# Pacing of the indirect row scatter and gather on the Pool queue, with the pre-norm reciprocal root moved earlier among the gathers

A Trainium2 kernel in raw Bass, reviewed for correctness before it was run.

## The reference

~~~python
import numpy as np
import jax
import jax.numpy as jnp
def _softmax(x, axis=-1):
    return jax.nn.softmax(x, axis=axis)
def _gelu(x):
    return jax.nn.gelu(x, approximate=True)
def _silu(x):
    return jax.nn.silu(x)
def _sigmoid(x):
    return jax.nn.sigmoid(x)
def _layernorm(x, axis=-1, eps=1e-05):
    m = jnp.mean(x, axis=axis, keepdims=True)
    v = jnp.var(x, axis=axis, keepdims=True)
    return (x - m) / jnp.sqrt(v + eps)
def _scatter_add(tgt, idx, src, axis=0):
    return tgt.at[idx].add(src)
def _segment_sum(src, seg, n):
    return jax.ops.segment_sum(src, seg, n)
kernel_name = 'mk_conv_attn_hybrid_d2_conv_nchw512_r4_3dd836'
def setup_inputs(seed: int=0):
    np.random.seed(seed)
    _w = jnp.asarray
    def _rec_inputs():
        import jax
        import jax.numpy as jnp
        _gk = jax.random.key(seed)
        x = -0.0002928 + 1 * jax.random.normal(jax.random.fold_in(_gk, 1), (8, 128, 32, 32), jnp.float32)
        return x
    x = _rec_inputs()
    def _L0_conv_setup():
        import jax, jax.numpy as jnp
        import numpy as np
        import math
        B, C, H, W = (8, 128, 32, 32)
        NH = 8
        G = 32
        EPS = 1e-06
        def group_norm(x, gamma, beta, groups=G, eps=EPS):
            b, c, h, w = x.shape
            xr = x.reshape(b, groups, c // groups, h, w)
            mu = xr.mean(axis=(2, 3, 4), keepdims=True)
            var = xr.var(axis=(2, 3, 4), keepdims=True)
            xn = ((xr - mu) * jax.lax.rsqrt(var + eps)).reshape(b, c, h, w)
            return xn * gamma[None, :, None, None] + beta[None, :, None, None]
        def conv2d(x, w, b, pad):
            y = jax.lax.conv_general_dilated(x, w, window_strides=(1, 1), padding=[(pad, pad), (pad, pad)], dimension_numbers=('NCHW', 'OIHW', 'NCHW'))
            return y + b[None, :, None, None]
        key = jax.random.key(seed)
        ks = jax.random.split(key, 20)
        def n(k, shape, s=0.02):
            return jax.random.normal(k, shape, dtype=jnp.float32) * s
        f32 = jnp.float32
        return {'hidden_states': jax.random.normal(ks[0], (B, C, H, W), dtype=f32), 'pre_g': jnp.ones(C, f32), 'pre_b': jnp.zeros(C, f32), 'norm_g': jnp.ones(C, f32), 'norm_b': jnp.zeros(C, f32), 'post_g': jnp.ones(C, f32), 'post_b': jnp.zeros(C, f32), 'pos_emb': n(ks[1], (1, C, 32, 32)), 'wq': n(ks[2], (C, C)), 'wk': n(ks[3], (C, C)), 'wv': n(ks[4], (C, C)), 'wq0': n(ks[5], (C // 2, C)), 'wq1': n(ks[6], (C // 2, C)), 'wk0': n(ks[7], (C // 2, C)), 'wk1': n(ks[8], (C // 2, C)), 'wv0': n(ks[9], (C // 2, C)), 'wv1': n(ks[10], (C // 2, C)), 'sa_w1': n(ks[11], (C // 8, C, 1, 1)), 'sa_b1': jnp.zeros(C // 8, f32), 'sa_w2': n(ks[12], (C // 8, C // 8, 3, 3)), 'sa_b2': jnp.zeros(C // 8, f32), 'sa_w3': n(ks[13], (1, C // 8, 1, 1)), 'sa_b3': jnp.zeros(1, f32), 'ff_w1': n(ks[14], (C, 2 * C)), 'ff_b1': jnp.zeros(C, f32), 'ff_w2': n(ks[15], (C, C)), 'ff_b2': jnp.zeros(C, f32), 'out_w': n(ks[16], (C, C)), 'out_b': jnp.zeros(C, f32)}
    _L0_conv_all = _L0_conv_setup()
    _L0_conv_in = {k: v for k, v in _L0_conv_all.items() if k in ('pre_g', 'pre_b', 'norm_g', 'norm_b', 'post_g', 'post_b', 'pos_emb', 'wq', 'wk', 'wv', 'wq0', 'wq1', 'wk0', 'wk1', 'wv0', 'wv1', 'sa_w1', 'sa_b1', 'sa_w2', 'sa_b2', 'sa_w3', 'sa_b3', 'ff_w1', 'ff_b1', 'ff_w2', 'ff_b2', 'out_w', 'out_b')}
    del _L0_conv_all
    def _L1_attn_setup():
        import jax, jax.numpy as jnp
        import numpy as np
        NUM_HEADS = 8
        SCALE = 16 ** (-0.5)
        key = jax.random.key(seed)
        k1, k2 = jax.random.split(key)
        B, S, D = (4, 512, 128)
        x = jax.random.normal(k1, (B, S, D), dtype=jnp.float32)
        w_qkv = jax.random.normal(k2, (D, 3 * D), dtype=jnp.float32) * D ** (-0.5)
        return {'x': x, 'w_qkv': w_qkv}
    _L1_attn_all = _L1_attn_setup()
    _L1_attn_in = {k: v for k, v in _L1_attn_all.items() if k in ('w_qkv',)}
    del _L1_attn_all
    def _L1_ffn_setup():
        import jax, jax.numpy as jnp
        import numpy as np
        TOP_K = 2
        key = jax.random.key(seed)
        ks = jax.random.split(key, 4)
        B, S, D, H, E = (2, 1024, 128, 512, 8)
        scale_in = 1.0 / np.sqrt(D)
        scale_h = 1.0 / np.sqrt(H)
        return {'x': jax.random.normal(ks[0], (B, S, D), dtype=jnp.float32), 'gate_w': jax.random.normal(ks[1], (D, E), dtype=jnp.float32) * scale_in, 'gate_b': jnp.zeros((E,), dtype=jnp.float32), 'w1': jax.random.normal(ks[2], (E, D, H), dtype=jnp.float32) * scale_in, 'b1': jnp.zeros((E, H), dtype=jnp.float32), 'w2': jax.random.normal(ks[3], (E, H, D), dtype=jnp.float32) * scale_h, 'b2': jnp.zeros((E, D), dtype=jnp.float32)}
    _L1_ffn_all = _L1_ffn_setup()
    _L1_ffn_in = {k: v for k, v in _L1_ffn_all.items() if k in ('gate_w', 'gate_b', 'w1', 'b1', 'w2', 'b2')}
    del _L1_ffn_all
    return {'x': x, 'L0_conv_pre_g': _L0_conv_in['pre_g'], 'L0_conv_pre_b': _L0_conv_in['pre_b'], 'L0_conv_norm_g': _L0_conv_in['norm_g'], 'L0_conv_norm_b': _L0_conv_in['norm_b'], 'L0_conv_post_g': _L0_conv_in['post_g'], 'L0_conv_post_b': _L0_conv_in['post_b'], 'L0_conv_pos_emb': _L0_conv_in['pos_emb'], 'L0_conv_wq': _L0_conv_in['wq'], 'L0_conv_wk': _L0_conv_in['wk'], 'L0_conv_wv': _L0_conv_in['wv'], 'L0_conv_wq0': _L0_conv_in['wq0'], 'L0_conv_wq1': _L0_conv_in['wq1'], 'L0_conv_wk0': _L0_conv_in['wk0'], 'L0_conv_wk1': _L0_conv_in['wk1'], 'L0_conv_wv0': _L0_conv_in['wv0'], 'L0_conv_wv1': _L0_conv_in['wv1'], 'L0_conv_sa_w1': _L0_conv_in['sa_w1'], 'L0_conv_sa_b1': _L0_conv_in['sa_b1'], 'L0_conv_sa_w2': _L0_conv_in['sa_w2'], 'L0_conv_sa_b2': _L0_conv_in['sa_b2'], 'L0_conv_sa_w3': _L0_conv_in['sa_w3'], 'L0_conv_sa_b3': _L0_conv_in['sa_b3'], 'L0_conv_ff_w1': _L0_conv_in['ff_w1'], 'L0_conv_ff_b1': _L0_conv_in['ff_b1'], 'L0_conv_ff_w2': _L0_conv_in['ff_w2'], 'L0_conv_ff_b2': _L0_conv_in['ff_b2'], 'L0_conv_out_w': _L0_conv_in['out_w'], 'L0_conv_out_b': _L0_conv_in['out_b'], 'L1_attn_w_qkv': _L1_attn_in['w_qkv'], 'L1_ffn_gate_w': _L1_ffn_in['gate_w'], 'L1_ffn_gate_b': _L1_ffn_in['gate_b'], 'L1_ffn_w1': _L1_ffn_in['w1'], 'L1_ffn_b1': _L1_ffn_in['b1'], 'L1_ffn_w2': _L1_ffn_in['w2'], 'L1_ffn_b2': _L1_ffn_in['b2']}
def reference(x, L0_conv_pre_g, L0_conv_pre_b, L0_conv_norm_g, L0_conv_norm_b, L0_conv_post_g, L0_conv_post_b, L0_conv_pos_emb, L0_conv_wq, L0_conv_wk, L0_conv_wv, L0_conv_wq0, L0_conv_wq1, L0_conv_wk0, L0_conv_wk1, L0_conv_wv0, L0_conv_wv1, L0_conv_sa_w1, L0_conv_sa_b1, L0_conv_sa_w2, L0_conv_sa_b2, L0_conv_sa_w3, L0_conv_sa_b3, L0_conv_ff_w1, L0_conv_ff_b1, L0_conv_ff_w2, L0_conv_ff_b2, L0_conv_out_w, L0_conv_out_b, L1_attn_w_qkv, L1_ffn_gate_w, L1_ffn_gate_b, L1_ffn_w1, L1_ffn_b1, L1_ffn_w2, L1_ffn_b2):
    import jax
    import jax.numpy as jnp
    def _L0_conv_ref(hidden_states, pre_g, pre_b, norm_g, norm_b, post_g, post_b, pos_emb, wq, wk, wv, wq0, wq1, wk0, wk1, wv0, wv1, sa_w1, sa_b1, sa_w2, sa_b2, sa_w3, sa_b3, ff_w1, ff_b1, ff_w2, ff_b2, out_w, out_b):
        import jax, jax.numpy as jnp
        import numpy as np
        import math
        B, C, H, W = (8, 128, 32, 32)
        NH = 8
        G = 32
        EPS = 1e-06
        def group_norm(x, gamma, beta, groups=G, eps=EPS):
            b, c, h, w = x.shape
            xr = x.reshape(b, groups, c // groups, h, w)
            mu = xr.mean(axis=(2, 3, 4), keepdims=True)
            var = xr.var(axis=(2, 3, 4), keepdims=True)
            xn = ((xr - mu) * jax.lax.rsqrt(var + eps)).reshape(b, c, h, w)
            return xn * gamma[None, :, None, None] + beta[None, :, None, None]
        def conv2d(x, w, b, pad):
            y = jax.lax.conv_general_dilated(x, w, window_strides=(1, 1), padding=[(pad, pad), (pad, pad)], dimension_numbers=('NCHW', 'OIHW', 'NCHW'))
            return y + b[None, :, None, None]
        b, c, h, w = hidden_states.shape
        S = h * w
        residual = hidden_states
        x = group_norm(hidden_states, pre_g, pre_b)
        x = x + pos_emb
        s1 = jax.nn.silu(conv2d(x, sa_w1, sa_b1, 0))
        s2 = jax.nn.silu(conv2d(s1, sa_w2, sa_b2, 1))
        spatial_weights = jax.nn.sigmoid(conv2d(s2, sa_w3, sa_b3, 0))
        spatial_enhanced = x * spatial_weights
        sh = group_norm(x, norm_g, norm_b).reshape(b, c, S).transpose(0, 2, 1)
        enc = sh
        hd = c // NH
        def split_heads(t):
            return t.reshape(b, S, NH, hd).transpose(0, 2, 1, 3)
        qh = split_heads(sh @ wq.T)
        kh = split_heads(enc @ wk.T)
        vh = split_heads(enc @ wv.T)
        scores = jnp.einsum('bhqd,bhkd->bhqk', qh, kh) / math.sqrt(hd)
        probs = jax.nn.softmax(scores, axis=-1)
        standard_out = jnp.einsum('bhqk,bhkd->bhqd', probs, vh)
        standard_out = standard_out.transpose(0, 2, 1, 3).reshape(b, S, c)
        msh = spatial_enhanced.reshape(b, c, S).transpose(0, 2, 1)
        parts = []
        for wqm, wkm, wvm in ((wq0, wk0, wv0), (wq1, wk1, wv1)):
            qm = msh @ wqm.T
            km = enc @ wkm.T
            vm = enc @ wvm.T
            sc = jnp.einsum('bqd,bkd->bqk', qm, km) / math.sqrt(qm.shape[-1])
            parts.append(jnp.einsum('bqk,bkd->bqd', jax.nn.softmax(sc, axis=-1), vm))
        multi_out = jnp.concatenate(parts, axis=-1)
        combined = jnp.concatenate([standard_out, multi_out], axis=-1)
        fused = jax.nn.silu(combined @ ff_w1.T + ff_b1) @ ff_w2.T + ff_b2
        final = fused @ out_w.T + out_b
        final = final.transpose(0, 2, 1).reshape(b, c, h, w)
        final = group_norm(final, post_g, post_b)
        return final + residual
    def _L1_attn_ref(x, w_qkv):
        import jax, jax.numpy as jnp
        import numpy as np
        NUM_HEADS = 8
        SCALE = 16 ** (-0.5)
        B, S, D = x.shape
        H = NUM_HEADS
        Dh = D // H
        qkv = x @ w_qkv
        q, k, v = jnp.split(qkv, 3, axis=-1)
        def heads(t):
            return t.reshape(B, S, H, Dh).transpose(0, 2, 1, 3)
        q, k, v = (heads(q), heads(k), heads(v))
        dots = jnp.einsum('bhqd,bhkd->bhqk', q, k) * SCALE
        attn = jax.nn.softmax(dots, axis=-1)
        out = jnp.einsum('bhqk,bhkd->bhqd', attn, v)
        return out.transpose(0, 2, 1, 3).reshape(B, S, D)
    def _L1_ffn_ref(x, gate_w, gate_b, w1, b1, w2, b2):
        import jax, jax.numpy as jnp
        import numpy as np
        TOP_K = 2
        B, S, D = x.shape
        E = gate_w.shape[1]
        flat_x = x.reshape(-1, D)
        gate_logits = flat_x @ gate_w + gate_b
        raw_weights = jax.nn.softmax(gate_logits, axis=-1)
        top_w, top_idx = jax.lax.top_k(raw_weights, TOP_K)
        one_hot = jax.nn.one_hot(top_idx, E, dtype=flat_x.dtype)
        gate_output = (one_hot * top_w[..., None]).sum(axis=-2)
        h = jax.nn.gelu(jnp.einsum('td,edh->teh', flat_x, w1) + b1, approximate=False)
        expert_out = jnp.einsum('teh,ehd->ted', h, w2) + b2
        combined = jnp.einsum('ted,te->td', expert_out, gate_output)
        return combined.reshape(B, S, -1)
    def _gn(v, G=32, eps=1e-05):
        B_, C_, H_, W_ = v.shape
        g = v.reshape(B_, G, C_ // G, H_, W_)
        m = jnp.mean(g, axis=(2, 3, 4), keepdims=True)
        s = jnp.var(g, axis=(2, 3, 4), keepdims=True)
        return ((g - m) / jnp.sqrt(s + eps)).reshape(v.shape)
    def _ln_c(v, eps=1e-06):
        m = jnp.mean(v, axis=1, keepdims=True)
        s = jnp.var(v, axis=1, keepdims=True)
        return (v - m) / jnp.sqrt(s + eps)
    def _ln_t(v, eps=1e-05):
        m = jnp.mean(v, axis=-1, keepdims=True)
        s = jnp.var(v, axis=-1, keepdims=True)
        return (v - m) / jnp.sqrt(s + eps)
    def _to_tokens(v):
        B_, C_, H_, W_ = v.shape
        return v.reshape(B_, C_, H_ * W_).transpose(0, 2, 1)
    def _from_tokens(t, like):
        B_, C_, H_, W_ = like.shape
        return t.transpose(0, 2, 1).reshape(B_, C_, H_, W_)
    x = _L0_conv_ref(x, L0_conv_pre_g, L0_conv_pre_b, L0_conv_norm_g, L0_conv_norm_b, L0_conv_post_g, L0_conv_post_b, L0_conv_pos_emb, L0_conv_wq, L0_conv_wk, L0_conv_wv, L0_conv_wq0, L0_conv_wq1, L0_conv_wk0, L0_conv_wk1, L0_conv_wv0, L0_conv_wv1, L0_conv_sa_w1, L0_conv_sa_b1, L0_conv_sa_w2, L0_conv_sa_b2, L0_conv_sa_w3, L0_conv_sa_b3, L0_conv_ff_w1, L0_conv_ff_b1, L0_conv_ff_w2, L0_conv_ff_b2, L0_conv_out_w, L0_conv_out_b)
    t = _to_tokens(x)
    t = t + _L1_attn_ref(_ln_t(t), L1_attn_w_qkv)
    t = t + _L1_ffn_ref(_ln_t(t), L1_ffn_gate_w, L1_ffn_gate_b, L1_ffn_w1, L1_ffn_b1, L1_ffn_w2, L1_ffn_b2)
    x = _from_tokens(t, x)
    return x
_drawn_inputs = setup_inputs
def setup_inputs(seed=0):
    import zlib
    import numpy as np
    out = dict(_drawn_inputs(seed))
    spreads = {'L0_conv_pre_g': (1.0, 0.6),
     'L0_conv_pre_b': (0.0, 0.8),
     'L0_conv_norm_g': (1.0, 0.6),
     'L0_conv_norm_b': (0.0, 0.8),
     'L0_conv_post_g': (1.0, 0.2),
     'L0_conv_post_b': (0.0, 0.1),
     'L0_conv_sa_b1': (0.0, 0.8),
     'L0_conv_sa_b2': (0.0, 2.0),
     'L0_conv_ff_b1': (0.0, 0.459),
     'L0_conv_ff_b2': (0.0, 0.1),
     'L0_conv_out_b': (0.0, 0.1),
     'L1_ffn_gate_b': (0.0, 0.276),
     'L1_ffn_b1': (0.0, 0.509),
     'L1_ffn_b2': (0.0, 0.325)}
    factors = {'L0_conv_pos_emb': 8.0,
     'L0_conv_wq': 8.0,
     'L0_conv_wk': 8.0,
     'L0_conv_wv': 8.0,
     'L0_conv_wq0': 8.0,
     'L0_conv_wq1': 8.0,
     'L0_conv_wk0': 8.0,
     'L0_conv_wk1': 8.0,
     'L0_conv_wv0': 8.0,
     'L0_conv_wv1': 8.0,
     'L0_conv_sa_w1': 8.0,
     'L0_conv_sa_w2': 8.0,
     'L0_conv_sa_w3': 8.0,
     'L0_conv_ff_w1': 7.648}
    for name, (base, spread) in spreads.items():
        noise = np.random.default_rng([zlib.crc32(name.encode()), seed]).standard_normal(out[name].shape)
        drawn = base * np.exp(spread * noise) if base else spread * noise
        out[name] = jnp.asarray(drawn.astype(out[name].dtype))
    for name, factor in factors.items():
        out[name] = (out[name] * factor).astype(out[name].dtype)
    return out
~~~

## The kernel before

This version passed the check below.

Parts that the change does not touch are left out, as marked.

~~~python
from contextlib import ExitStack
import concourse.bass as bass
from concourse import mybir
F32 = mybir.dt.float32
BF16 = mybir.dt.bfloat16
U32 = mybir.dt.uint32
I32 = mybir.dt.int32
ACT = mybir.ActivationFunctionType
ALU = mybir.AluOpType
AX = mybir.AxisListType
P = 128
S = 1024
HALF = 512
NT = S // P
NH = 8
HD = P // NH
GH = 4
RUNS = (3, 2, 1)
PIECES = sum(RUNS)
ROWS = PIECES * HD
NE = 8
HID = 512
NC = HID // P
SIDE = 32
MULTI = 2
MD = 64
STEPS = 16
TILES = 2 * S // P + NE - 1
GROUP = 4
GROUPS = -(-TILES // GROUP)
WBUFS = 8
VW = HD + 1
ROUTES = 2 * NT
EPS_GN, EPS_LN = 1e-6, 1e-5
SC = 0
OB = 4
SM = 5
MX = 6
WEIGHTS = ["wk", "wq", "wv", "wkB", "wqB", "wvB", "ffa", "ffb", "ff2", "out",
           "wvm", "wkm0", "wkm1", "wqm0", "wqm1", "ident", "group", "ones"]
VECTORS = ["pre_g", "pre_b", "norm_g", "norm_b", "post_g", "post_b", "ff_b1", "ff_b2", "out_b",
           "sa_b1", "sa_b2", "sa_b3", "neg_half"]
HEAD_BLOCKS = NH * NT * 2
ALL_BLOCKS = HEAD_BLOCKS + MULTI * NT * 2
UNIT = HEAD_BLOCKS // 4
A_FRONT = 64
B_EARLY = 44
FAMILIES = {"a0": (0, 0, A_FRONT, 0), "a1": (0, A_FRONT, ALL_BLOCKS, 1), "b": (1, 0, HEAD_BLOCKS, 0)}
START_WINDOW = {0: ["pre"], 1: ["norm"]}
CONV_WINDOW = {0: ["turn_a1_1"], 1: ["tro0"], 2: ["tro1"], 3: ["tro2"], 4: ["tro3"], 8: ["tra0"], 9: ["trn0"],
# ... lines 51 to 53 left out
CONV_EXTRA = {5: ["stats_e"], 7: ["norm_e"], 15: ["routes"], 21: ["gates"], 30: ["biases"]}
PARTS_WINDOW = {2: ["tra3"], 4: ["tob0"], 6: ["tob1"], 12: ["tg0"], 14: ["tg1"]}
EXPERT_WINDOW = {1: ["ff1"], 2: ["ff2"], 3: ["outp"], 4: ["post"], 5: ["tg2"], 7: ["tr_x"], 8: ["tg3"], 10: ["tr_nb"],
                 11: ["kB"], 12: ["qB"], 13: ["vB"], 14: ["tg4"], 17: ["tg5"], 25: ["turn_b_0"]}
TOKEN_WINDOW = {1: ["pre"], 4: ["turn_b_1"], 5: ["norm"], 8: ["kA0"], 9: ["kA1"], 10: ["qA0"], 11: ["qA1"],
# ... lines 59 to 61 left out
FIRST_WINDOW = {0: ["kA0"], 1: ["kA1"], 2: ["qA0"], 3: ["qA1"], 4: ["c10"], 5: ["c11"], 6: ["vA0"], 7: ["vA1"],
                8: ["vm0"], 9: ["vm1"], 10: ["c2"], 13: ["c30"], 15: ["c31"], 16: ["turn_a0_0"]}
TOKEN_EXTRA = {0: ["start_pre"], 3: ["start_x1"], 7: ["start_xh"]}
CONV_BLOCKS = (4, 3, 3, 3, 3, 1, 3, 2, 4, 4, 2) + (4, 3, 4, 2, 3, 5, 5, 4, 2) + (4,) * 8 + (0,) * 4
TOKEN_BLOCKS = (5, 5, 5, 5) + (4,) * 8 + (5, 5, 5, 5, 4, 4, 4) + (5, 5, 5, 5, 6, 6) + (5, 5, 5, 6, 6, 5) + (0,)
HALVES = {"ff2": ("ff_act", "ff2_half"), "outp": ("ff2", "outp_half"), "tr_x": ("xr", "trx_half"),
          "tr_nb": ("ln_b", "trn_half"), "kB": ("xh_b", "kb_half"), "qB": ("xh_b", "qb_half")}
PAIR_SLOT = 14
SLOT_PAIRS = 2
TURN_PAIR = UNIT // 2
BETWEEN_PAIRS = {0: "tg4", 7: "tg5", TURN_PAIR: "turn_b_0"}
LAST_NORM = ("tro", "trn", "logits", "slots", "trg", "b2")
LAST_TILES = {0: ["tg0", "tg1"], 5: ["tg2"], 9: ["tg3"], 13: ["tg4"], 17: ["tg5"]}
LAST_RESULT = {0: ["res0", "res1"]}
SLOTS = TILES + 2
# ... lines 77 to 81 left out
def conv_blocks(n):
    return turns_of(CONV_BLOCKS, [("a1", j) for j in range(A_FRONT, ALL_BLOCKS)])[n]
def token_blocks(n, token, front):
    late = [("a0", j) for j in range(A_FRONT)]
    if not token:
        return turns_of((0,) * 10 + (5, 5, 5, 5, 6, 6) + (5, 5, 5, 6, 6, 5) + (0,) * 10, late)[n]
    blocks = turns_of(TOKEN_BLOCKS, [("b", j) for j in range(B_EARLY, HEAD_BLOCKS)] + late)[n]
    return [b for b in blocks if front or b[0] == "b"]
def unit_of(j):
    return j // UNIT
# ... lines 92 to 117 left out
def build(nc, x, pos, wts, vecs, sa1, sa2, sa3, w1, b1, w2, b2, gw, gb, iota, out):
    NB = x.shape[0]
    ctx = ExitStack()
    with ctx:
        def sb(name, shape, dt=F32):
            return ctx.enter_context(nc.sbuf_tensor(name, shape, dt))
        def sem(name):
            return ctx.enter_context(nc.semaphore(name))
        ps = ctx.enter_context(nc.psum_tensor("ps", [P, 8, HALF], F32))
# ... lines 127 to 232 left out
        parts_dram = nc.dram_tensor("parts_dram", (2, 2, P, 3, S), BF16, kind="Internal").ap()
        maxrow_dram = nc.dram_tensor("maxrow_dram", (2, 5, 3, 2 * NT, P), BF16, kind="Internal").ap()
        x_dram = nc.dram_tensor("x_dram", (TILES * P, P), F32, kind="Internal").ap()
        y_dram = nc.dram_tensor("y_dram", (TILES * P, P), F32, kind="Internal").ap()
# ... lines 237 to 251 left out
        hid_ready, gelu_done, y_ready, y_used = sem("hid_ready"), sem("gelu_done"), sem("y_ready"), sem("y_used")
        rows_scattered = sem("rows_scattered")
        rows_gathered = [sem("rows_gathered0"), sem("rows_gathered1")]
        rows_loaded, y_stored = ([sem(f"{n}{k}") for k in range(2)] for n in ("rows_loaded", "y_stored"))
        done = {name: sem(name) for name in (
# ... lines 257 to 275 left out
        def early_banks(d):
            turned = sum(at < d for at in BETWEEN_PAIRS)
            return pair() if (d + turned) % 2 else ps[:, MX:MX + 2, :]
        with nc.Block() as block:
            @block.sync
            def _(sp):
# ... lines 282 to 290 left out
                sp.wait_ge(pool_set, 4)
                for at in range(0, TILES, NT):
                    n = min(NT, TILES - at)
                    sp.dma_start(x_dram[at * P:(at + n) * P, :].rearrange("(p t) c -> p t c", t=n), tok[:, 0:n, :]
                                 ).then_inc(rows_cleared, 16)
                sp.wait_ge(weights_in, 16 * len(loads))
# ... lines 297 to 311 left out
            def _(dve):
                dve.memset(conv_in[:, :, :], 0.0).then_inc(consts_set, 1)
                dve.memset(low[:, :], 0.0).then_inc(consts_set, 1)
                dve.memset(ks[ROWS:ROWS + 3, 0:1, :, :], 1.0).then_inc(consts_set, 1)
                dve.memset(va[0][:, :, :], 1.0).then_inc(consts_set, 1)
                dve.memset(one_b[:, :], 1.0).then_inc(consts_set, 1)
                dve.memset(ps[:, OB, :], 1.0).then_inc(consts_set, 1)
                dve.memset(sa2x[:, :, :], 0.0).then_inc(consts_set, 1)
                dve.wait_ge(weights_in, 16 * 14)
                dve.wait_ge(consts_set, 7)
                dve.tensor_copy(sa2x[:, :, 0:HD], sa2w[:, :, :]).then_inc(consts_set, 1)
                at_b2 = VECTORS.index("sa_b2")
                dve.tensor_scalar(half_2[:, :], vec2[:, at_b2:at_b2 + 1], 0.5, None, ALU.mult).then_inc(consts_set, 1)
                for i, name in enumerate(("ff_b1", "sa_b1", "sa_b2", "sa_b3")):
                    dve.tensor_scalar(half_b[:, i:i + 1], v(name), 0.5, None, ALU.mult).then_inc(consts_set, 1)
                dve.memset(both[:, :, :], 0.0).then_inc(consts_set, 1)
                dve.memset(run_a[:, :, :], 0.0).then_inc(consts_set, 1)
                dve.memset(run_b[:, :, :], 0.0).then_inc(consts_set, 1)
                dve.tensor_scalar(step_e[:, :, :], iow[:, :, :], float(P), None, ALU.mult).then_inc(consts_set, 1)
                dve.wait_ge(pool_set, 5)
                dve.tensor_scalar(below[:, :], int_a[:, 0:P], 0.0, -1.0, ALU.is_gt, ALU.add).then_inc(int_used, 1)
                dve.wait_ge(pool_set, 6)
                dve.tensor_scalar(tri_e[:, :, :].rearrange("p a b -> p (a b)"), int_a[:, 0:NE * NE], 0.0, float(P),
                                  ALU.is_gt, ALU.mult).then_inc(int_used, 1)
                dve.wait_ge(pool_set, 7)
                dve.tensor_copy(tile_at[:, :, :].rearrange("p a b -> p (a b)"), int_a[:, :]).then_inc(int_used, 1)
                dve.wait_ge(int_used, 3)
                stripes = ta[:, 0:P].rearrange("p (j c) -> p j c", c=2 * HD)
                dve.memset(stripes[:, :, 0:HD], 1.0).then_inc(consts_set, 1)
                dve.memset(stripes[:, :, HD:2 * HD], 0.0).then_inc(consts_set, 1)
                dve.wait_ge(consts_set, 19)
                dve.tensor_tensor(ta[:, P:2 * P], ta[:, 0:P], w("ident"), ALU.mult).then_inc(consts_set, 1)
                dve.wait_ge(consts_set, 20)
                dve.tensor_reduce(even[:, :], ta[:, P:2 * P], AX.X, ALU.add).then_inc(consts_set, 1)
                dve.tensor_copy(w("wkm0")[:, MD:P], w("wkm1")[:, MD:P]).then_inc(consts_set, 1)
                dve.tensor_copy(w("wqm0")[:, MD:P], w("wqm1")[:, MD:P]).then_inc(consts_set, 1)
                dve.wait_ge(consts_set, 23)
        def sync_program(sp, img, conv, experts, token, front, small):
            def spread_parts(a, i):
                sp.wait_ge(done[f"{'kq'[i]}3_{'ab'[a]}"], 2 if a == 0 else 1)
                sp.dma_start(parts_dram[a, i], parts[:, i, :, :]).then_inc(parts_out[a][i], 16)
            def spread_group(a, i, g):
                sp.wait_ge(parts_out[a][i], 16)
                for run, count in enumerate(RUNS):
                    first = sum(RUNS[0:run])
                    for j in range(count):
                        dst = (ks, qs)[i][HD * (first + j):HD * (first + j + 1), slot_of(a, g), :, :]
                        src = parts_dram[a, i, :, (j, run)[i], :].rearrange("(h two d) s -> two d h s", two=2, d=HD)
                        sp.dma_start(dst, src[g]).then_inc(spread[a][g], 16)
            def spread_max(f, u):
                a, _, _, first = FAMILIES[f]
                n = u - first + 1
                sp.wait_ge(rows_split[f], n)
                sp.dma_start(maxrow_dram[a, u].rearrange("r c s -> c r s"), maxrow[:, u % 2, :, :]).then_inc(rows_out[f], 16)
                sp.wait_ge(rows_out[f], 16 * n)
                if u < 4:
                    sp.dma_start(qs[ROWS:ROWS + 3, slot_of(a, u // 2), :, cols(u % 2)],
                                 maxrow_dram[a, u].rearrange("r (h t) s -> r h (t s)", h=GH)).then_inc(rows_in[f], 16)
                else:
                    for m in range(MULTI):
                        sp.dma_start(mrow[MD * m:MD * m + 3, :],
                                     maxrow_dram[a, u, :, m * NT:(m + 1) * NT, :].rearrange("r t s -> r (t s)")
                                     ).then_inc(rows_in[f], 16)
            def fetch(i):
                k = i % WBUFS
                if i == 3 and conv:
                    sp.wait_ge(blocks_used["a1"], ALL_BLOCKS - A_FRONT)
                elif i == 4 and conv:
                    sp.wait_ge(small_full, small["tra3"])
                elif 5 <= i < WBUFS and conv:
                    sp.wait_ge(mpv_done, STEPS)
                    sp.wait_ge(keys_added, 2 * (NT - 2))
                if i >= WBUFS:
                    sp.wait_ge(y_ready, i - WBUFS + 1)
                e = sp.value_load(tile_e[0:1, i:i + 1], min_val=0, max_val=NE - 1)
                for j, src in enumerate((w1, w2)):
                    sp.dma_start(expert_bufs[k][:, j, :], src[:, bass.ds(e, 1), :].rearrange("p a c -> p (a c)")
                                 ).then_inc(weights_ready[k], 16)
            def load_rows(g):
                if g >= 2:
                    sp.wait_ge(small_full, small[f"tg{g - 2}"])
                elif conv:
                    sp.wait_ge(pv_done[0], 2 * STEPS)
                n = min(GROUP, TILES - GROUP * g)
                sp.dma_start(rows_x[g % 2][:, 0:n * P].rearrange("p (t c) -> p t c", t=n),
                             x_dram[GROUP * P * g:(GROUP * g + n) * P, :].rearrange("(t p) c -> p t c", p=P)
                             ).then_inc(rows_loaded[g % 2], 16)
            def store_rows(g):
                sp.wait_ge(y_used, g + 1)
                n = min(GROUP, TILES - GROUP * g)
                sp.dma_start(y_dram[GROUP * P * g:(GROUP * g + n) * P, :].rearrange("(t p) c -> p t c", p=P),
                             rows_y[g % 2][:, 0:n * P].rearrange("p (t c) -> p t c", t=n)).then_inc(y_stored[g % 2], 16)
            def load_next():
                sp.wait_ge(done["xr"], 2)
                sp.dma_start(xin[:, :], x[bass.ds((img + 1) % NB, 1)].rearrange("a p s -> (a p) s")).then_inc(x_in, 16)
            if conv:
                spread_max("a1", 1)
                spread_max("a1", 2)
            if conv:
                spread_max("a1", 3)
                spread_max("a1", 4)
            if experts:
                sp.wait_ge(done["tile_e"], 1)
                for i in range(4):
                    fetch(i)
                sp.wait_ge(rows_scattered, 16 * ROUTES)
                load_rows(0)
                load_rows(1)
                for i in range(4, TILES):
                    fetch(i)
                    if i in (7, 8):
                        load_rows(i - 5)
                    if i in (12, 16, 20):
                        store_rows(i // GROUP - 3)
                    if i in (12, 16):
                        load_rows(4 + i // 16)
                    if i == 18 and token and front:
                        load_next()
            elif token:
                load_next()
            if token:
                sp.wait_ge(pv_done[0], 2 * STEPS)
                spread_parts(1, 0)
                spread_parts(1, 1)
                spread_group(1, 0, 0)
                spread_group(1, 1, 0)
            if experts:
                store_rows(GROUPS - 3)
                store_rows(GROUPS - 2)
            if token:
                spread_max("b", 0)
            if experts:
                store_rows(GROUPS - 1)
            if token:
                for i in range(2):
                    spread_group(1, i, 1)
                spread_max("b", 1)
            if token and not front:
                spread_max("b", 2)
                spread_max("b", 3)
            if front:
                spread_parts(0, 0)
                spread_group(0, 0, 0)
                spread_parts(0, 1)
                if token:
                    spread_max("b", 2)
                spread_group(0, 1, 0)
                if token:
                    spread_max("b", 3)
            if front:
                if token:
                    sp.wait_ge(pv_done[1], STEPS)
                for i in range(2):
                    spread_group(0, i, 1)
            if experts and token:
                sp.wait_ge(small_free, small["res1"])
                last = (img - 1 + NB) % NB
                sp.dma_start(out[bass.ds(last, 1)].rearrange("a p s -> (a p) s"), xe[:, :]).then_inc(out_done, 16)
            elif experts:
                for h in range(2):
                    sp.wait_ge(small_free, small[f"res{h}"])
                    sp.dma_start(out[NB - 1, :, cols(h)], xe[:, cols(h)]).then_inc(out_done, 16)
            if front:
                spread_max("a0", 0)
                sp.wait_ge(spread[0][0], 16 * 2 * PIECES)
                sp.wait_ge(spread[0][1], 16 * 2 * PIECES)
                sp.wait_ge(rows_in["a0"], 16)
            if experts:
                sp.wait_ge(out_done, 16 if token else 32)
        def pool_program(pool, conv, experts, token, front, small):
            def rstd(name, n):
                pool.wait_ge(done[name.replace("rstd", "var")], 1)
                pool.tensor_tensor(rs[:, 0:n], vn[:, 0:n], v("neg_half").to_broadcast([P, n]),
                                   ALU.pow).then_inc(done[name], 1)
            def gather_rows():
                pool.wait_ge(y_stored[0], 16 * ((GROUPS + 1) // 2))
                pool.wait_ge(y_stored[1], 16 * (GROUPS // 2))
                for h in range(2):
                    for k in range(2):
                        for t in range(4 * h, 4 * h + 4):
                            if token and front and (h, k, t) == (1, 1, 4):
                                rstd("pre_rstd", 1)
                            pool.indirect_dma_start(
                                out=routed[:, k, t, :], out_offset=None, in_=y_dram,
                                in_offset=bass.IndirectOffsetOnAxis(ap=slot_u[:, k, t:t + 1], axis=0)
                            ).then_inc(rows_gathered[h], 16)
            def combine_rows():
                pool.wait_ge(rows_gathered[0], 8 * ROUTES)
                pool.wait_ge(rows_gathered[1], 8 * ROUTES)
                pool.wait_ge(done["gate_k"], 1)
                for k in range(2):
                    pool.tensor_tensor(routed[:, k, :, :], routed[:, k, :, :],
                                       gate_k[:, k, :].unsqueeze(2).to_broadcast([P, NT, P]), ALU.mult
                                       ).then_inc(done["weighted"], 1)
                for k in range(2):
                    pool.wait_ge(done["weighted"], k + 1)
                    if k == 1:
                        pool.wait_ge(done["combined"], 1)
                    pool.tensor_tensor(toke[:, :, :], toke[:, :, :], routed[:, k, :, :], ALU.add
                                       ).then_inc(done["combined"], 1)
            if experts:
                rstd("ln_rstd_e", NT)
                pool.wait_ge(done["slots"], 1)
                for k in range(2):
                    for t in range(NT):
                        pool.indirect_dma_start(
                            out=x_dram, out_offset=bass.IndirectOffsetOnAxis(ap=slot_u[:, k, t:t + 1], axis=0),
                            in_=lnt[:, t, :], in_offset=None).then_inc(rows_scattered, 16)
                pool.wait_ge(rows_scattered, 16 * ROUTES)
            if experts and not token:
                gather_rows()
            if token:
                rstd("post_rstd", 1)
                rstd("ln_rstd_b", NT)
                if experts:
                    gather_rows()
                if experts and not front:
                    combine_rows()
            if front:
                if not (token and experts):
                    rstd("pre_rstd", 1)
                rstd("norm_rstd", 1)
                for i, x in enumerate("kq"):
                    for h in range(2):
                        pool.wait_ge(done[f"{x}2_a"], h + 1)
                        pool.tensor_tensor(parts[:, i, 2, cols(h)], rem[:, cols(h)], parts[:, i, 1, cols(h)],
                                           ALU.subtract).then_inc(done[f"{x}3_a"], 1)
                if token and experts:
                    combine_rows()
                for h in range(2):
                    pool.wait_ge(done["tanh1"], h + 1)
                    pool.wait_ge(small_free, small[f"c1{h}"])
                    for dx in range(3):
                        qd = slice(32 * dx, 32 * dx + 32)
                        lo, hi = max(0, 1 - dx), min(SIDE, SIDE + 1 - dx)
                        def shifted(ap):
                            return ap[qd, cols(h)].rearrange("p (y x) -> p y x", x=SIDE)[:, :, lo + dx - 1:hi + dx - 1]
                        dst = conv_in[qd, 1 + 16 * h:17 + 16 * h, lo:hi]
                        pool.tensor_tensor(dst, shifted(ta), shifted(tb), ALU.mult).then_inc(done["conv_in_dx"], 1)
                        pool.wait_ge(done["conv_in_dx"], 3 * h + dx + 1)
                        pool.tensor_tensor(dst, dst, shifted(tb), ALU.add).then_inc(done["conv_in"], 1)
                for h in range(2):
                    pool.wait_ge(small_free, small[f"c3{h}"])
                    pool.tensor_tensor(gated[:, cols(h)], ta[:, cols(h)], x1[:, cols(h)], ALU.mult
                                       ).then_inc(done["gated"], 1)
                    pool.wait_ge(done["gated"], 2 * h + 1)
                    pool.tensor_tensor(gated[:, cols(h)], gated[:, cols(h)], x1[:, cols(h)], ALU.add
                                       ).then_inc(done["gated"], 1)
                pool.wait_ge(done["gated"], 4)
            if experts:
                pool.wait_ge(done["combined"], 2)
                pool.dma_reset(range(rows_scattered.num, rows_gathered[1].num + 1))
        def tensor_program(pe, conv, experts, token, front, small):
            def start_small(name):
                if small[name] > 1:
                    pe.wait_ge(small_free, small[name] - 1)
            def max_block(f, j):
                a, first, _, _ = FAMILIES[f]
                u = unit_of(j)
                h, t, k = block_of(j)
                n = j - first
                if (f, j) == ("a0", 0):
                    pe.wait_ge(spread[0][0], 16 * 2 * PIECES)
                    if token:
                        pe.wait_ge(blocks_used["b"], HEAD_BLOCKS)
                if f == "b" and j == B_EARLY:
                    pe.wait_ge(spread[1][0], 16 * 2 * PIECES)
                if f == "b" and j == 2 * UNIT:
                    pe.wait_ge(spread[1][1], 16 * 2 * PIECES)
                if u == 4:
                    if h == 0:
                        multi_pair(j)
                    return
                if n >= 2:
                    pe.wait_ge(blocks_used[f], n - 1)
                slot, tile = slot_of(a, u // 2), u % 2 * NT // 2 + t
                pe.matmul(ps[:, MX + n % 2, :], qs[0:ROWS, slot, h, tile * P:(tile + 1) * P],
                          ks[0:ROWS, slot, h, cols(k)], start=True, stop=True).then_inc(blocks_ready[f], 1)
            def multi_pair(j):
                _, t, k = block_of(j)
                if j == HEAD_BLOCKS:
                    pe.wait_ge(small_free, small["km1"])
                    pe.wait_ge(small_free, small["qm1"])
                pe.wait_ge(blocks_used["a1"], j - A_FRONT)
                for m in range(MULTI):
                    rows = slice(MD * m, MD * (m + 1))
                    pe.matmul(ps[:, MX + m, :], qmh[rows, t * P:(t + 1) * P], kmh[rows, cols(k)],
                              start=True, stop=True).then_inc(blocks_ready["a1"], 1)
            def early_pair(d):
                j = 2 * d
                h, t, k = block_of(j)
                tile = unit_of(j) * NT // 2 + t
                if d == 0:
                    pe.wait_ge(done["k_even"], 1)
                    pe.wait_ge(done["q1_b"], 2)
                    pe.wait_ge(blocks_used["a1"], ALL_BLOCKS - A_FRONT)
                before = d - 1 if d - 1 in BETWEEN_PAIRS else d - 2
                if before >= 0:
                    pe.wait_ge(blocks_used["b"], 2 * (before + 1))
                if d == 2:
                    pe.wait_ge(small_free, small["vB"])
                if d - 2 in BETWEEN_PAIRS and (experts or d - 2 == TURN_PAIR):
                    pe.wait_ge(small_free, small[BETWEEN_PAIRS[d - 2]])
                for i in range(2):
                    rows = slice(32 * (h + i), 32 * (h + i + 1))
                    pe.matmul(early_banks(d)[:, i, :], parts[rows, 1, 0, tile * P:(tile + 1) * P],
                              k_even[rows, cols(k)], start=True, stop=True).then_inc(blocks_ready["b"], 1)
            def transposes(bank, src, count=4, rows=P):
                for t in range(count):
                    mm = pe.transpose(ps[0:rows, bank, t * P:(t + 1) * P], src(t), w("ident"))
                return mm
            def half_product(weight, src, h, m=P):
                return pe.matmul(ps[0:m, SM, :], weight, src[:, cols(h)], start=True, stop=True)
            def small_product(name):
                start_small(name)
                if name.startswith("turn"):
                    _, f, u = name.split("_")
                    u = int(u)
                    if (f, u) != ("a1", 1):
                        pe.wait_ge(max_ready[f], u - FAMILIES[f][1] // UNIT + 1)
                    mm = pe.transpose(ps[0:2 * NT, SM, 0:P], negmax[:, u, :], w("ident"))
                elif name.startswith("tra"):
                    f = int(name[3:])
                    pe.wait_ge(o_taken[0], f + 1)
                    mm = transposes(SM, lambda t: oatt[:, f, t * P:(t + 1) * P])
                elif name.startswith("tob"):
                    q = int(name[3:])
                    mm = transposes(SM, lambda t: tok[:, 4 * q + t, :])
                elif name in ("pre", "norm", "post"):
                    pe.wait_ge(done[f"{name}_stats"], 1)
                    mm = pe.matmul(ps[:, SM, 0:2], w("group"), mv[:, 0, :], start=True, stop=True)
                elif name in ("kA0", "kA1", "qA0", "qA1"):
                    pe.wait_ge(done["xh_a"], 1)
                    mm = half_product(w("w" + name[0]), xh, int(name[2]))
                elif name in ("vA0", "vA1", "vm0", "vm1"):
                    h = int(name[2])
                    for t in range(4):
                        tt = 4 * h + t
                        mm = pe.matmul(ps[:, SM, t * P:(t + 1) * P], xh[:, tt * P:(tt + 1) * P],
                                       w("wv" if name[1] == "A" else "wvm"), start=True, stop=True)
                elif name in ("c10", "c11"):
                    pe.wait_ge(done["x1"], 1)
                    mm = half_product(sa1w[:, :], x1, int(name[2]), 96)
                elif name == "c2":
                    pe.wait_ge(done["conv_in"], 6)
                    for dy in range(3):
                        for h in range(2):
                            mm = pe.matmul(ps[32 * h:32 * h + 32, SM, :], sa2x[:, dy, :],
                                           conv_in[:, 16 * h + dy:16 * h + dy + 16, :].rearrange("p y x -> p (y x)"),
                                           start=(dy == 0), stop=(dy == 2))
                elif name in ("c30", "c31"):
                    rows = slice(32 * int(name[2]), 32 * int(name[2]) + 32)
                    pe.wait_ge(done["conv2"], 1)
                    mm = pe.matmul(ps[:, SM, :], sa3x[rows, :], conv2[rows, 0:HALF], start=True, stop=True)
                elif name.startswith("km"):
                    mm = half_product(w("wkm0"), xh, int(name[2]))
                elif name.startswith("qm"):
                    mm = half_product(w("wqm0"), gated, int(name[2]))
                elif name.startswith("tro"):
                    f = int(name[3:])
                    if f == 3:
                        pe.wait_ge(last_taken, 1)
                    mm = transposes(SM, lambda t: oatt[:, f, t * P:(t + 1) * P])
                elif name.startswith("trn"):
                    h = int(name[3:])
                    pe.wait_ge(done["ln_e"], 1)
                    mm = transposes(SM, lambda t: lnt[:, 4 * h + t, :])
                elif name == "logits":
                    pe.wait_ge(done["xe"], 2)
                    for t in range(NT):
                        mm = pe.matmul(ps[:, SM, t * NE:(t + 1) * NE], xe[:, t * P:(t + 1) * P], gww[:, :],
                                       start=True, stop=True)
                elif name.startswith("trg"):
                    h = int(name[3:])
                    pe.wait_ge(done["gates"], 1)
                    mm = transposes(SM, lambda t: gate[:, 4 * h + t, :], rows=NE)
                elif name == "slots":
                    pe.wait_ge(done["routes"], 1)
                    pe.matmul(ps[:, SM, 0:NT * NE], below[:, :], both[:, 4:NT + 4, :].rearrange("p t e -> p (t e)"),
                              start=True, stop=False)
                    pe.matmul(ps[:, SM, 0:NT * NE], w("ones"), run_a[:, 4:NT + 4, :].rearrange("p t e -> p (t e)"),
                              start=False, stop=True)
                    mm = pe.matmul(ps[:, SM, NT * NE:(NT + 1) * NE], w("ones"), run_a[:, NT + 3, :], start=True, stop=True)
                elif name.startswith("tg"):
                    g = int(name[2:])
                    pe.wait_ge(rows_loaded[g % 2], 16 * (g // 2 + 1))
# ... lines 698 to 863 left out
            if experts or token:
# ... lines 865 to 883 left out
                if not token:
                    for name in small.token.get(0, ()):
                        small_product(name)
            if front and not token:
                small_product("pre")
                small_product("norm")
            if front or token:
                for n in range(2 * STEPS):
                    attention_step(1, n, token_blocks(n, token, front), token)
                    for name in small.token.get(n, ()):
                        small_product(name)
                if token:
                    weigh_values(1, 2 * STEPS - 1)
        def scalar_program(act, conv, experts, token, front, small):
            def half(dst, src, bias):
                act.activation(dst, src, ACT.Identity, bias=bias, scale=0.5).then_inc(small_free, 1)
# ... lines 900 to 904 left out
            def small_product(name):
# ... lines 906 to 946 left out
                elif name == "ff1":
                    if experts:
                        act.wait_ge(rows_scattered, 16 * ROUTES)
                    act.wait_ge(done["ff1_half"], 1)
                    act.activation(ta[:, cols(0)], ps[:, pair_bank(0), :], ACT.Tanh, bias=half_b[:, 0:1], scale=0.5
# ... lines 952 to 1050 left out
            if experts and token:
                act.wait_ge(warmed, 1)
                act.wait_ge(gelu_done, NC * TILES)
                act.activation(warm[:, :], half_b[:, 0:1], ACT.Exp).then_inc(warmed, 1)
            if front or token:
                for n in range(2 * STEPS):
                    if token:
# ... lines 1058 to 1066 left out
                    for name in small.token.get(n, ()):
                        small_product(name)
        def vector_program(dve, conv, experts, token, front, small):
            chain = [0]
            stream = []
# ... lines 1072 to 1472 left out
            if experts and not token:
                for h in range(2):
                    dve.wait_ge(rows_gathered[h], 8 * ROUTES)
                    for k in range(2):
                        for t in range(4 * h, 4 * h + 4):
# ... lines 1478 to 1484 left out
                        if k == 0:
                            sync()
            if front and not token:
                start_pre()
                small_product("pre")
# ... lines 1490 to 1492 left out
                start_xh()
            if front or token:
                late = []
                stream.extend((n, b) for n in range(2 * STEPS) for b in token_blocks(n, token, front))
                for n in range(2 * STEPS):
                    names = small.token.get(n, ())
                    late_now = [x for x in names[-1:] if x != "turn_a0_0"]
                    attention_step(n, late + (TOKEN_EXTRA.get(n, []) if token and front else []),
                                   names[:len(names) - len(late_now)])
                    late = list(late_now)
        def run_block(img, conv, experts, token, front, small):
            sync_program(nc.sync, img, conv, experts, token, front, small)
            pool_program(nc.gpsimd, conv, experts, token, front, small)
            tensor_program(nc.tensor, conv, experts, token, front, small)
            scalar_program(nc.scalar, conv, experts, token, front, small)
            vector_program(nc.vector, conv, experts, token, front, small)
            nc.all_engine_barrier(sems_to_clear=cleared)
        run_block(0, False, False, False, True, Windows(start=START_WINDOW, token=FIRST_WINDOW))
# ... lines 1511 to 1521 left out
def kernel(**inputs):
# ... lines 1523 to 1527 left out
    NB = g["x"].shape[0]
# ... lines 1529 to 1542 left out
    }
    def column(vals, at=(0,)):
        o = np.zeros(P, f32)
        for a in at:
            o[a:a + len(vals)] = vals
        return o
# ... lines 1549 to 1576 left out
    for name, a in arrays.items():
        a = np.ascontiguousarray(a)
        feed[f"in_{name}"] = a
        args.append(nc.dram_tensor(f"in_{name}", a.shape, mybir.dt.from_np(a.dtype), kind="ExternalInput").ap())
    out = nc.dram_tensor("out_0", (NB, P, S), F32, kind="ExternalOutput").ap()
# ... lines 1582 to 1585 left out
~~~

## The change

The change limits how many indirect DMAs the Pool queue has outstanding while the expert rows are scattered to `x_dram` and gathered from `y_dram`. Each scatter is issued after all earlier ones have completed, and gathers run in a window of two, carried across the boundary between the two halves. Because the paced gathers now take longer to issue, the `pre_rstd` step moves from the thirteenth gather to the eighth, so that the next image's group norm is not held up.

~~~diff
--- before.py
+++ after.py
@@ -488,10 +488,15 @@
                 pool.wait_ge(y_stored[1], 16 * (GROUPS // 2))
                 for h in range(2):
                     for k in range(2):
                         for t in range(4 * h, 4 * h + 4):
-                            if token and front and (h, k, t) == (1, 1, 4):
+                            if token and front and (h, k, t) == (0, 1, 3):
                                 rstd("pre_rstd", 1)
+                            at = 4 * k + t % 4
+                            if at >= 2:
+                                pool.wait_ge(rows_gathered[h], 16 * (at - 1))
+                            elif h == 1:
+                                pool.wait_ge(rows_gathered[0], 16 * (NT - 1 + at))
                             pool.indirect_dma_start(
                                 out=routed[:, k, t, :], out_offset=None, in_=y_dram,
                                 in_offset=bass.IndirectOffsetOnAxis(ap=slot_u[:, k, t:t + 1], axis=0)
                             ).then_inc(rows_gathered[h], 16)
@@ -513,8 +518,10 @@
                 rstd("ln_rstd_e", NT)
                 pool.wait_ge(done["slots"], 1)
                 for k in range(2):
                     for t in range(NT):
+                        if (k, t) != (0, 0):
+                            pool.wait_ge(rows_scattered, 16 * (NT * k + t))
                         pool.indirect_dma_start(
                             out=x_dram, out_offset=bass.IndirectOffsetOnAxis(ap=slot_u[:, k, t:t + 1], axis=0),
                             in_=lnt[:, t, :], in_offset=None).then_inc(rows_scattered, 16)
                 pool.wait_ge(rows_scattered, 16 * ROUTES)
~~~

## The check

The check is the build for the chip, then a run in the instruction-level simulator with its race detector on. The run must end, and the outputs must be finite and agree with the reference within bounds. The ways it can end:

A. it passes
B. a data race: two accesses to the same memory (SBUF, PSUM or DRAM) that nothing orders, a PSUM bank conflict among them
C. a semaphore race: a wait that different increments can meet, or an increment or clear that is not ordered with a wait and can change what the wait sees
D. deadlock or hang: instructions wait on each other for ever, whether the build finds the cycle, the simulator stops, or the run times out
E. NaN or inf turns up in an output or on the way
F. wrong values: finite, but they differ from the reference by more than the check allows
G. a read of memory that was never written or still holds another tile's data, or an access out of bounds
H. the build refuses the kernel: no space, an operand or instruction that the hardware rules do not allow, or a check of the builder such as low-precision accumulation
I. the chip stops the program with an error

## The review, before the run

**Scatter counts.** Before scatter number i = `NT * k + t`, Pool waits `rows_scattered` ≥ 16·i. Exactly i scatters have been issued by then, so the wait asks for everything outstanding. Only one set of increments can meet it, and one DMA is in flight at a time. The final wait of 16·`ROUTES` = 256 and the waits on SP and ACT keep their meaning. Safe.

**Gather counts.** Each half puts eight DMAs on `rows_gathered[h]`, with `at = 4 * k + t % 4` running from 0 to 7.
- At `at` = 2 the wait is 16 with two DMAs issued. At `at` = 7 it is 96 with seven issued.
- For h = 1, the first two waits are on `rows_gathered[0]`: 112 with eight issued, then 128 with eight issued.
- From `at` = 2 of h = 1 the waits are on `rows_gathered[1]`, again 16·(`at` − 1).

No wait asks for more than has been issued, so the counts cannot deadlock.

**Which increments meet the gather waits.** This is the place that deserves the least trust. At `at` = 2, gathers 0 and 1 are both in flight and both use `.then_inc(rows_gathered[h], 16)`. The wait for 16 is meant to say "gather 0 has landed". Nothing orders gather 0's completion before gather 1's. Gather 1 can supply the 16, or the two can supply parts of it.

The Trainium skill's page "DMA: Bandwidth & Descriptors" says that a count shared by two DMAs in flight can be filled by the later one's early engine completions. It asks for one semaphore per in-flight slot, and says that one queue does not order completions.

The same ambiguity holds at every `at` from 2 to 7 in both halves, and at the wait for 112. Only the wait for 128 asks for a complete set.

The visible older DMA waits avoid this shape:
- `rows_loaded[g % 2]`, `y_stored[g % 2]` and `weights_ready[k]` have one semaphore per buffer.
- `spread_max` drains `rows_out[f]` before its next DMA.
- `rows_gathered` itself is split by half and was previously waited on only at its total, `8 * ROUTES` = 128.

**Data behind those waits.** The gathers write disjoint `routed[:, k, t, :]` slices. `combine_rows` and the DVE path still wait for the full 128 of each half. An early pass of a pacing wait therefore exposes no stale bytes. The fault would be a semaphore race, with no data race or wrong value following from it.

**Moved `rstd("pre_rstd", 1)`.** It now blocks Pool on the pre-norm variance before the eighth gather. That variance comes from `xin`, which `load_next` loads after `done["xr"]`, and from `start_pre` and the `pre` product in the token window. In the token block the gathered rows are used by Pool's own `combine_rows`, which comes later. No cycle through the variance appears. The condition is met once, at h = 0, k = 1, t = 3, so `pre_rstd` is still incremented once. In `front` blocks that do not have both `token` and experts, the separate call remains.

**Memory.** `y_dram` is read only after both `y_stored` totals (48 and 48, with `GROUPS` = 6). `slot_u` is ready through `done["slots"]`. Shapes, offsets and arithmetic are unchanged. No new SBUF, PSUM or DRAM region is touched.

**Clearing.** The number of increments is unchanged. Pool waits for both gather totals before `dma_reset` in the blocks that call `combine_rows`. In the final experts block, DVE waits for them and Pool waits for `done["combined"]`.

**Remaining doubt.** If the detector treats DMAs from one Pool queue as completing in issue order, each gather wait has a single meaning and the version passes.

Chances: A 0.30, B 0.03, C 0.60, D 0.03, E 0.005, F 0.01, G 0.005, H 0.015, I 0.005.

Forecast: C

## The result

The version failed with a semaphore race.

~~~text
SemaphoreRace: Pool (I-4354) waits for semaphore $162 rows_gathered0 >= 16, which can be met by Pool (I-4348) (incremented it to 16) and also by Pool (I-4351) (incremented it to 32): on hardware the wait may pass after either.
~~~

## The repair

A later version passed the same check. Against the failing version:

~~~diff
--- before.py
+++ after.py
@@ -483,25 +483,20 @@
                 pool.wait_ge(done[name.replace("rstd", "var")], 1)
                 pool.tensor_tensor(rs[:, 0:n], vn[:, 0:n], v("neg_half").to_broadcast([P, n]),
                                    ALU.pow).then_inc(done[name], 1)
             def gather_rows():
                 pool.wait_ge(y_stored[0], 16 * ((GROUPS + 1) // 2))
                 pool.wait_ge(y_stored[1], 16 * (GROUPS // 2))
                 for h in range(2):
                     for k in range(2):
                         for t in range(4 * h, 4 * h + 4):
-                            if token and front and (h, k, t) == (0, 1, 3):
+                            if token and front and (h, k, t) == (1, 1, 4):
                                 rstd("pre_rstd", 1)
-                            at = 4 * k + t % 4
-                            if at >= 2:
-                                pool.wait_ge(rows_gathered[h], 16 * (at - 1))
-                            elif h == 1:
-                                pool.wait_ge(rows_gathered[0], 16 * (NT - 1 + at))
                             pool.indirect_dma_start(
                                 out=routed[:, k, t, :], out_offset=None, in_=y_dram,
                                 in_offset=bass.IndirectOffsetOnAxis(ap=slot_u[:, k, t:t + 1], axis=0)
                             ).then_inc(rows_gathered[h], 16)
             def combine_rows():
                 pool.wait_ge(rows_gathered[0], 8 * ROUTES)
                 pool.wait_ge(rows_gathered[1], 8 * ROUTES)
                 pool.wait_ge(done["gate_k"], 1)
                 for k in range(2):
@@ -513,19 +508,19 @@
                     if k == 1:
                         pool.wait_ge(done["combined"], 1)
                     pool.tensor_tensor(toke[:, :, :], toke[:, :, :], routed[:, k, :, :], ALU.add
                                        ).then_inc(done["combined"], 1)
             if experts:
                 rstd("ln_rstd_e", NT)
                 pool.wait_ge(done["slots"], 1)
                 for k in range(2):
                     for t in range(NT):
-                        if (k, t) != (0, 0):
+                        if conv and (k, t) != (0, 0):
                             pool.wait_ge(rows_scattered, 16 * (NT * k + t))
                         pool.indirect_dma_start(
                             out=x_dram, out_offset=bass.IndirectOffsetOnAxis(ap=slot_u[:, k, t:t + 1], axis=0),
                             in_=lnt[:, t, :], in_offset=None).then_inc(rows_scattered, 16)
                 pool.wait_ge(rows_scattered, 16 * ROUTES)
             if experts and not token:
                 gather_rows()
             if token:
                 rstd("post_rstd", 1)
~~~

## Which parts matter

Each of these was run through the same check:

- only the part of the repair at lines 492 to 498 (from `if token and front and (h, k, t) == (0, 1, 3):`) of the failing version: passed the check
- only the part of the repair at lines 522 to 522 (from `if (k, t) != (0, 0):`) of the failing version: failed with a semaphore race, as before

## Why

The fault lies in the pacing waits added to `gather_rows`. The eight gathers of one half all end in `.then_inc(rows_gathered[h], 16)`, and from the third gather on Pool first runs `pool.wait_ge(rows_gathered[h], 16 * (at - 1))`.

The message can be tied to a loop trip by counting. A wait on `rows_gathered0` for 16 arises only where h = 0 and 16·(`at` − 1) = 16, so `at` = 2, which is k = 0, t = 2. Two gathers were issued before it, `at` = 0 and `at` = 1, with no wait on `rows_gathered[0]` between them, because `if at >= 2:` skips both and `elif h == 1:` does not apply.

Both may therefore still be in flight when the wait is reached. They are the two increments the tool names: one took the semaphore to 16 and the other to 32. Nothing orders their completions, so the wait may pass after either. The Trainium skill's page "DMA: Bandwidth & Descriptors" says the same of the hardware: DMAs on one queue need not complete in order, and a count shared by two DMAs in flight can be filled by the later one.

The later gather waits have the same shape. At `at` = 3 the wait is 32 with three issued, and at `at` = 7 it is 96 with seven issued. The first gather of h = 1 waits for 112 on `rows_gathered[0]` with eight issued. Only the second wait of h = 1, for 128 of 128, asks for everything issued on its semaphore. The tool reported only the first of these waits, so whether it would flag the others is not run.

The part of the repair at lines 492 to 498 removes the fault. It deletes both pacing waits and moves `rstd("pre_rstd", 1)` back to `(1, 1, 4)`, and alone it passes. The runs do not separate the waits from the `rstd` move. But the message names a wait on `rows_gathered0`, and `rstd` neither waits on nor increments that semaphore, so deleting the waits must be the working step.

The waits that remain on `rows_gathered` ask for `8 * ROUTES` = 128, the full total of a half, and only all eight gathers can supply that. This is a real cure of the ambiguity, paid for by giving up the pacing of the gathers.

The `if conv and (k, t) != (0, 0):` line in the scatter loop has nothing to do with the fault. Alone it failed as before, and the part that passes alone leaves the scatter waits in every experts block. Those waits ask for 16·(`NT * k + t`) with exactly `NT * k + t` scatters issued, so each drains everything outstanding and has one meaning.

Two other repairs would keep some pacing. One waits for 16·`at` on the half's own semaphore, and for all 128 of `rows_gathered[0]` before the first gather of h = 1, a full drain as in the scatter loop. The other gives alternate gathers separate semaphores, which would also have to be cleared and reset. Neither was run.

The message does not say in which experts block the named instructions lie, since `gather_rows` is called with and without `token`.

## On a chip

From the code shown, the early pass would do no harm to data: the gathers write disjoint `routed[:, k, t, :]` slices, and the readers in `combine_rows` and on the Vector engine wait for the full `8 * ROUTES`. The wait really can pass before the first gather has fully landed on a chip, by the Trainium skill's page "DMA: Bandwidth & Descriptors", but it would then only let the next gather be issued, which the earlier passing version did with no wait at all. No run on a chip is shown.

## The review in hindsight

The review was right in both letter and place. The deciding step was to set each threshold against the number of DMAs issued by then: "At `at` = 2, gathers 0 and 1 are both in flight and both use `.then_inc(rows_gathered[h], 16)`." That is the wait and the pair of increments in the tool's message.

It also told apart the scatter waits, which drain everything outstanding, from the gather waits, which do not. The run that kept every scatter wait and passed bears this out.

It further separated the ambiguous wait from data harm by pointing to the unchanged waits for 128. The chance it left for a pass rested on whether the detector treats one queue as completing in issue order, and the message settles that it does not.

## What to carry to other kernels

When a change adds a wait on a semaphore that several DMAs share, compare the threshold with the total increment of all DMAs issued by then. If the threshold is smaller and no earlier wait already covers it, the wait does not say which DMA has landed, even when all of them come from one queue. Either wait for the full total, as the scatter loop here does, or give each in-flight slot its own semaphore, as the Trainium skill's page "DMA: Bandwidth & Descriptors" advises. The check rejected such a wait here although, in the code shown, it only paced issue and no data depended on it.
